# A change to a kernel

A Trainium2 kernel in Tile for eight cores. Each change is traced through the code before it is run; then its result is given, and at the end why.

## The inputs

From the reference program:

~~~python
kernel_name = 'mk_xattn_ffn_d1_seqx_r8_0e5efb'
~~~

The reference program's inputs, by name, type and shape, before any split over the cores:

~~~text
x: bfloat16 [16, 128, 256]
ctx_2048: bfloat16 [16, 128, 256]
mask_Bx1x2048_fk1: bfloat16 [16, 1, 256]
L0_xattn_Wq: bfloat16 [128, 128]
L0_xattn_bq: bfloat16 [128]
L0_xattn_Wk: bfloat16 [128, 128]
L0_xattn_bk: bfloat16 [128]
L0_xattn_Wv: bfloat16 [128, 128]
L0_xattn_bv: bfloat16 [128]
L0_ffn_w_norm: bfloat16 [256]
L0_ffn_w_gv: bfloat16 [2048, 256]
L0_ffn_w_out: bfloat16 [256, 1024]
~~~

## The kernel

This version passes the check below.

~~~python
import math
import concourse.bass as bass
import concourse.tile as tile
from concourse import mybir
from concourse.libnrt import PhysicalAddress
from concourse.replica_groups import get_dma_mask_from_physical
from concourse.masks import make_identity
BF = mybir.dt.bfloat16
F16 = mybir.dt.float16
F32 = mybir.dt.float32
ALU = mybir.AluOpType
ACTF = mybir.ActivationFunctionType
AX = mybir.AxisListType
CORES = ("core_a", "core_b", "hbm")
ALL = [list(range(8))]
EPS = 1e-5
MAGIC = 1536.0
NOK = 8 * 68 * 128 - 0.5
ISQ = 1.0 / math.sqrt(8.0)
def input_shard_spec():
    return {
        "x": (CORES, None, None),
        "ctx_2048": (CORES, None, None),
        "mask_Bx1x2048_fk1": (CORES, None, None),
        "L0_ffn_w_gv": (CORES, None),
        "L0_ffn_w_out": (None, CORES),
    }
def kernel(tc, ins, outs):
    nc = tc.nc
    out = outs[0]
    et = mybir.EngineType
    order = {et.PE, et.DVE, et.Activation, et.Pool, et.SP}
    with (
        tc.manual_schedule(engines=order),
        tc.sbuf_pool(name="const", bufs=1) as cp,
        tc.sbuf_pool(name="work", bufs=2) as wp,
        tc.sbuf_pool(name="exps", bufs=6) as ep,
        tc.psum_pool(name="pbig", bufs=2) as pb,
        tc.psum_pool(name="pmm", bufs=2) as pm,
        tc.psum_pool(name="pone", bufs=1) as p1,
    ):
        x_sb = cp.tile([128, 2, 256], BF, name="x_sb")
        c_sb = cp.tile([128, 2, 256], BF, name="c_sb")
        wq = cp.tile([128, 128], BF, name="wq")
        wk = cp.tile([128, 128], BF, name="wk")
        wv = cp.tile([128, 128], BF, name="wv")
        bq = cp.tile([128, 1], BF, name="bq")
        bk = cp.tile([128, 1], BF, name="bk")
        bv = cp.tile([128, 128], BF, name="bv")
        ms = cp.tile([128, 4], BF, name="ms")
        wn = cp.tile([128, 256], BF, name="wn")
        wgv = cp.tile([128, 2, 256], BF, name="wgv")
        wo = cp.tile([128, 2, 128], BF, name="wo")
        nc.scalar.preload_act_table_set("natural_log_exp_and_others")
        x_in = ins["x"][:, :, :].rearrange("b c t -> c b t")
        c_in = ins["ctx_2048"][:, :, :].rearrange("b c t -> c b t")
        dz = cp.tile([128, 128], BF, name="dz")
        nc.vector.memset(dz[:], 0.0)
        nc.sync.dma_start(out=x_sb[:, 0, :], in_=x_in[:, 0, :])
        nc.gpsimd.dma_start(out=c_sb[:, 0, :], in_=c_in[:, 0, :])
        nc.scalar.dma_start(out=wk[:], in_=ins["L0_xattn_Wk"][:, :])
        nc.sync.dma_start(out=wq[:], in_=ins["L0_xattn_Wq"][:, :])
        nc.scalar.dma_start(out=bk[:], in_=ins["L0_xattn_bk"][:].rearrange("(p o) -> p o", o=1))
        nc.sync.dma_start(out=bq[:], in_=ins["L0_xattn_bq"][:].rearrange("(p o) -> p o", o=1))
        nc.sync.dma_start(out=wgv[:], in_=ins["L0_ffn_w_gv"][:, :].rearrange("(k p) d -> p k d", p=128))
        nc.sync.dma_start(out=wo[:], in_=ins["L0_ffn_w_out"][:, :].rearrange("(k p) h -> p k h", p=128))
        nc.sync.dma_start(out=wv[:], in_=ins["L0_xattn_Wv"][:, :])
        nc.sync.dma_start(out=c_sb[:, 1, :], in_=c_in[:, 1, :])
        nc.sync.dma_start(out=ms[:], in_=ins["mask_Bx1x2048_fk1"][:, 0, :].rearrange("b (k p) -> p (b k)", p=128))
        nc.sync.dma_start(out=x_sb[:, 1, :], in_=x_in[:, 1, :])
        nc.sync.dma_start(out=wn[:], in_=ins["L0_ffn_w_norm"][:].partition_broadcast(128))
        nc.sync.dma_start(out=bv[:], in_=ins["L0_xattn_bv"][:].partition_broadcast(128))
        ident = cp.tile([128, 128], BF, name="ident")
        make_identity(nc, ident[:])
        pw = cp.tile([128, 4], F32, name="pw")
        nc.vector.memset(pw[:], -0.5)
        nc.vector.memset(pw[:, 1:2], 0.5)
        nc.vector.memset(pw[:, 2:3], -1.0)
        ones = cp.tile([128, 128], F32, name="ones")
        nc.vector.memset(ones[:], 2.0 ** -19)
        eps = cp.tile([128, 1], F32, name="eps")
        nc.vector.memset(eps[:], EPS)
        magic = cp.tile([128, 1], F32, name="magic")
        nc.vector.memset(magic[:], MAGIC)
        nmagic = cp.tile([128, 1], F32, name="nmagic")
        nc.vector.memset(nmagic[:], -MAGIC)
        kg = cp.tile([128, 2, 4, 256], F16, name="kg")
        wu = p1.tile([128, 512], F32, name="wu", tag="po")
        def warm(n):
            for _ in range(n):
                nc.tensor.matmul(wu[:, 0:128], dz[:], dz[:], start=True, stop=True)
        ones_bf = cp.tile([128, 128], BF, name="ones_bf")
        nc.gpsimd.memset(ones_bf[:], 1.0)
        nc.vector.memset(kg[:, 0], 0.0)
        ident16 = cp.tile([128, 128], F16, name="ident16")
        nc.vector.tensor_copy(ident16[:], ident[:])
        cen = cp.tile([128, 2, 258], F16, name="cen")
        nc.gpsimd.memset(cen[:], -1.0 / 256.0)
        for i in range(2):
            nc.gpsimd.tensor_scalar(cen[:, i, 128 * i : 128 * i + 128], ident[:], -1.0 / 256.0, None, ALU.add)
        nc.gpsimd.memset(cen[:, :, 256:257], 0.0)
        nc.gpsimd.memset(cen[:, :, 257:258], 1.0 / 256.0)
        mjf = cp.tile([128, 4], F32, name="mjf")
        nc.vector.reduce_sum(mjf[:], ident[:].rearrange("p (g j d) -> p j g d", g=4, j=4), axis=AX.XY)
        st = cp.tile([128, 2, 6], F32, name="st")
        mv = cp.tile([128, 2, 2], F32, name="mv")
        vps = cp.tile([128, 2], F32, name="vps")
        rst = cp.tile([128, 2], F32, name="rst")
        xn = cp.tile([128, 2, 256], F16, name="xn")
        wqT = cp.tile([128, 128], BF, name="wqT")
        wkT = cp.tile([128, 128], BF, name="wkT")
        wvT = cp.tile([128, 128], BF, name="wvT")
        def flip(w, wt, eng, pool=pm, tag="mm"):
            pt = pool.tile([128, 128], BF, name="pt", tag=tag)
            nc.tensor.transpose(pt[:], w[:], ident[:])
            if eng is nc.scalar:
                eng.copy(wt[:], pt[:])
            else:
                eng.tensor_copy(wt[:], pt[:])
        kf = cp.tile([128, 256], F16, name="kf")
        qm = cp.tile([128, 2, 4, 256], F16, name="qm")
        q_sb = cp.tile([128, 256], F16, name="q_sb")
        v_sb = cp.tile([128, 4, 16, 9], F16, name="v_sb")
        bq32 = cp.tile([128, 1], F32, name="bq32")
        bqj = cp.tile([128, 4], F32, name="bqj")
        bk32 = cp.tile([128, 1], F32, name="bk32")
        ms32 = cp.tile([128, 4], F32, name="ms32")
        cm = cp.tile([128, 4, 258], F16, name="cm")
        xhi = cp.tile([128, 2, 258], BF, name="xhi")
        xlo = cp.tile([128, 2, 258], BF, name="xlo")
        e16 = 16.0 * EPS / math.sqrt(1.0 + EPS)
        ehi = math.ldexp(round(math.ldexp(e16, 20)), -20)
        nc.vector.memset(xhi[:, :, 257:258], 0.0)
        nc.vector.memset(xlo[:, :, 257:258], 0.0)
        nc.vector.memset(xhi[:, :, 256:257], ehi)
        nc.vector.memset(xlo[:, :, 256:257], e16 - ehi)
        wall = cp.tile([128, 8, 512], BF, name="wall")
        wall2 = cp.tile([128, 8, 256], BF, name="wall2")
        mw = cp.tile([128, 2], F32, name="mw")
        mwe = cp.tile([128, 1], F32, name="mwe")
        wnf = cp.tile([128, 256], F32, name="wnf")
        wraw = cp.tile([128, 768], BF, name="wraw")
        wsum = cp.tile([128, 2], F32, name="wsum")
        wsall = cp.tile([128, 8, 2], F32, name="wsall")
        def k_mm(b, pool=pm, tag="mm"):
            pk = pool.tile([128, 256], F32, name="pk", tag=tag)
            nc.tensor.matmul(pk[:], wkT[:], c_sb[:, b, :], start=True, stop=True)
            return pk
        def q_mm(b, pool=pm, tag="mm"):
            pq = pool.tile([128, 256], F32, name="pq", tag=tag)
            nc.tensor.matmul(pq[:], wqT[:], xn[:, b, :], start=True, stop=True)
            return pq
        def gather(dst, src):
            with tc.collective(replica_groups=ALL, shared_outs=[dst], sems=1) as cc:
                (recv,) = cc.sems
                n = cc.remote_dma_broadcast_einops(dst, src, remote_sem=recv, repeat="R p f -> S p R f")
                cc.wait_inc(recv, n, acquire=[dst])
        def vprep_mm():
            pv = p1.tile([128, 4, 128], F32, name="pv", tag="px")
            for i in range(4):
                nc.tensor.matmul(pv[:, i, :], c_sb[:, i // 2, (i % 2) * 128 : (i % 2) * 128 + 128], wvT[:], start=True, stop=True)
            return pv
        def vprep_ev(pv):
            nc.vector.tensor_tensor(
                v_sb[:, :, :, 0:8], pv[:].rearrange("p i (h d) -> p i h d", h=16),
                ms32[:].unsqueeze(2).unsqueeze(3).broadcast_to([128, 4, 16, 8]), ALU.mult)
            nc.vector.tensor_copy(v_sb[:, :, :, 8], ms32[:].unsqueeze(2).broadcast_to([128, 4, 16]))
        def w_flip():
            pw6 = pm.tile([128, 6, 128], BF, name="pw6", tag="mm")
            for d in range(2):
                for k in range(2):
                    nc.tensor.transpose(pw6[:, 2 * d + k, :], wgv[:, k, d * 128 : d * 128 + 128], ident[:])
            for k in range(2):
                nc.tensor.transpose(pw6[:, 4 + k, :], wo[:, k, :], ident[:])
            return pw6
        thr = cp.tile([128, 2], F32, name="thr")
        nthr = cp.tile([128, 2], F32, name="nthr")
        wneg = cp.tile([128, 768], BF, name="wneg")
        wqt = cp.tile([128, 768], BF, name="wqt")
        def w_mean(pws):
            nc.tensor.matmul(pws[:], ones[:], wsall[:].rearrange("p r f -> p (r f)"), start=True, stop=True)
            tot = cp.tile([128, 2], F32, name="tot")
            nc.vector.reduce_sum(tot[:], pws[:].rearrange("p (r f) -> p f r", f=2), axis=AX.X)
            nc.vector.tensor_scalar(tot[:, 1:2], tot[:, 1:2], 2.0, None, ALU.mult)
            nc.vector.tensor_scalar(nthr[:], tot[:], EPS, -0.5, ALU.max, ALU.mult)
            nc.vector.tensor_scalar(thr[:], tot[:], EPS, 0.5, ALU.max, ALU.mult)
            nc.vector.tensor_scalar(mw[:], tot[:], EPS, None, ALU.max)
            nc.vector.tensor_scalar(mwe[:], tot[:, 0:1], EPS, EPS, ALU.max, ALU.mult)
        def w_quant(i):
            lo, hi = ((0, 512), (512, 768))[i]
            nc.vector.tensor_scalar(wneg[:, lo:hi], wraw[:, lo:hi], nthr[:, i : i + 1], -1.0, ALU.is_lt, ALU.mult)
            nc.vector.scalar_tensor_tensor(wqt[:, lo:hi], wraw[:, lo:hi], thr[:, i : i + 1], wneg[:, lo:hi], ALU.is_gt, ALU.add)
        def w_send(i):
            lo, hi = ((0, 512), (512, 768))[i]
            gather((wall, wall2)[i][:], wqt[:, lo:hi])
        okc = cp.tile([128, 68], BF, name="okc")
        okn = cp.tile([128, 1], F32, name="okn")
        okj = cp.tile([128, 68], F32, name="okj")
        flag = cp.tile([128, 1], mybir.dt.int32, name="flag")
        def check_den(b):
            r = rdens[b][:].rearrange("p t h -> p (t h)")
            c = okc[:, 32 * b : 32 * b + 32]
            lo = wp.tile([128, 32], BF, name="lo")
            nc.gpsimd.tensor_scalar(lo[:], r, 1e-35, None, ALU.is_ge)
            nc.gpsimd.tensor_scalar(c, r, 1e25, None, ALU.is_le)
            nc.gpsimd.tensor_tensor(c, c, lo[:], ALU.mult)
        def check_mask():
            one = cp.tile([128, 4], BF, name="one")
            nc.gpsimd.tensor_scalar(one[:], ms32[:], 1.0, None, ALU.is_equal)
            nc.gpsimd.tensor_scalar(okc[:, 64:68], ms32[:], 0.0, None, ALU.is_equal)
            nc.gpsimd.tensor_tensor(okc[:, 64:68], okc[:, 64:68], one[:], ALU.add)
        def check_mm(p):
            nc.tensor.matmul(p[:, 0:68], ones_bf[:], okc[:], start=True, stop=True)
            nc.scalar.activation(okj[:], p[:, 0:68], ACTF.Copy, accum_out=okn[:])
        rdens = {}
        o_all = [cp.tile([128, 8, 256], BF, name=f"o_all{b}") for b in range(2)]
        x1s = {}
        pos = {}
        es = {}
        def pv_mm(b, jp, gp, ks=(0, 1)):
            if b not in pos:
                pos[b] = p1.tile([128, 2, 16, 9], F32, name="po", tag="po")
            steps = [(k, gi, ji, t) for k in ks for gi in range(2) for ji in range(2) for t in range(2)]
            for k, gi, ji, t in steps:
                h = 4 * (2 * gp + gi) + 2 * jp + ji
                at_start = (k, gi, ji, t) == (0, 0, 0, 0) and jp + gp == 0
                at_end = (k, gi, ji, t) == (1, 1, 1, 1) and (jp, gp) == (1, 1 - b)
                nc.tensor.matmul(
                    pos[b][:, t, h, :], es[b, jp, gp, k][:, gi, ji, t * 128 : t * 128 + 128],
                    v_sb[:, 2 * b + k, h, :], start=at_start, stop=at_end)
        def pv_last(t, k):
            if k == 0:
                pool, tag = ((pm, "mm"), (pb, "big"))[t]
                pos["last", t] = pool.tile([128, 2, 2, 9], F32, name="pol", tag=tag)
            for gi in range(2):
                for ji in range(2):
                    e = es[1, 1, 1, 0][:, gi, ji, t * 128 : t * 128 + 128] if k == 0 else es["last", t][:, gi, ji, :]
                    nc.tensor.matmul(
                        pos["last", t][:, gi, ji, :], e, v_sb[:, 2 + k, 4 * (2 + gi) + 2 + ji, :],
                        start=(k + gi + ji == 0), stop=(k + gi + ji == 3))
        def x_center(b):
            m = mv[:, b, 0:1]
            nc.gpsimd.tensor_scalar(xhi[:, b, 0:256], x_sb[:, b, :], m, None, ALU.subtract)
        def x_mask(b):
            for i in (2 * b, 2 * b + 1):
                nc.vector.tensor_scalar(cm[:, i, :], cen[:, i % 2, :], ms32[:, i : i + 1], None, ALU.mult)
        def x_rest(b):
            m = mv[:, b, 0:1]
            nc.vector.scalar_tensor_tensor(xlo[:, b, 0:256], x_sb[:, b, :], m, xhi[:, b, 0:256], ALU.subtract, ALU.subtract)
        def x_add(b, parts=(0, 1, 2, 3)):
            if 0 in parts:
                x1s[b] = p1.tile([128, 258], F32, name="px", tag="px")
            px = x1s[b]
            for i, (w, r) in enumerate((
                    (ident, xhi[:, b, :]), (ident, xlo[:, b, :]), (bv, cm[:, 2 * b, :]), (bv, cm[:, 2 * b + 1, :]))):
                if i in parts:
                    nc.tensor.matmul(px[:], w[:], r, start=(i == 0), stop=False)
        def finish_attn(b):
            po = pos[b]
            rden = wp.tile([128, 2, 16], F32, name="rden")
            at = wp.tile([128, 2, 128], F16, name="at")
            rdens[b], ats[b] = rden, at
            a4 = at[:].rearrange("p t (h d) -> p t h d", h=16)
            parts = ([slice(0, 16)], [slice(0, 10), slice(12, 14)])[b]
            for hs in parts:
                nc.vector.reciprocal(rden[:, :, hs], po[:, :, hs, 8])
            for hs in parts:
                nc.vector.tensor_tensor(
                    a4[:, :, hs, :], po[:, :, hs, 0:8],
                    rden[:, :, hs].unsqueeze(3).broadcast_to([128, 2, hs.stop - hs.start, 8]), ALU.mult)
        def finish_last(t):
            pol, rden, at = pos["last", t], rdens[1], ats[1]
            r2 = rden[:, t].rearrange("p (g j) -> p g j", g=4)[:, 2:4, 2:4]
            nc.vector.reciprocal(r2, pol[:, :, :, 8])
            a4 = at[:, t].rearrange("p (g j d) -> p g j d", g=4, j=4)
            nc.vector.tensor_tensor(
                a4[:, 2:4, 2:4, :], pol[:, :, :, 0:8], r2.unsqueeze(3).broadcast_to([128, 2, 2, 8]), ALU.mult)
        def x1_mm(b):
            for t in range(2):
                nc.tensor.matmul(x1s[b][:], ats[b][:, t, :], cm[:, 2 * b + t, :], start=False, stop=(t == 1))
        ats = {}
        class Ffn:
            def __init__(self, b, tiles=None):
                self.b, self.p, self.g, self.vs = b, {}, {}, {}
                self.squared = False
                self.tiles = {} if tiles is None else tiles
            def t(self, shape, name, dt=F32):
                if name not in self.tiles:
                    self.tiles[name] = wp.tile(shape, dt, name=name)
                return self.tiles[name]
            def square_dve(self):
                px = x1s[self.b]
                st2 = self.t([128, 6], "st2")
                mv2 = self.t([128, 2], "mv2")
                nc.vector.bn_stats(st2[:], px[:, 0:256])
                nc.vector.bn_aggr(mv2[:], st2[:])
                self.z = self.t([128, 2], "z")
                nc.gpsimd.tensor_scalar(self.z[:, 0:1], mv2[:, 1:2], 1.0 + EPS, EPS * EPS, ALU.mult, ALU.add)
            def square_act(self):
                self.z = self.t([128, 2], "z")
                sq = self.t([128, 257], "sq")
                nc.scalar.activation(
                    sq[:], x1s[self.b][:, 0:257], ACTF.Square, scale=math.sqrt((1.0 + EPS) / 256.0), accum_out=self.z[:, 0:1])
                self.squared = True
            def stats(self, hooks=(lambda: None,) * 4):
                px = x1s[self.b]
                if not self.squared:
                    self.square_dve()
                self.si = self.t([128, 1], "si")
                nc.gpsimd.tensor_tensor(self.si[:], self.z[:, 0:1], pw[:, 1:2], ALU.pow)
                hooks[0]()
                xw = self.t([128, 256], "xw")
                nc.vector.tensor_tensor(xw[:], px[:, 0:256], wnf[:], ALU.mult)
                mx = self.t([128, 1], "mx")
                nc.vector.tensor_reduce(mx[:], xw[:], axis=AX.X, op=ALU.max, apply_absolute_value=True)
                hooks[1]()
                s = self.t([128, 1], "s")
                nc.vector.reciprocal(s[:], self.si[:])
                mh = self.t([128, 1], "mh")
                nc.vector.tensor_scalar(mh[:], mx[:], self.si[:], 1.0 / 127.0, ALU.max, ALU.mult)
                hooks[3]()
                ch = self.t([128, 1], "ch")
                nc.vector.reciprocal(ch[:], mh[:])
                sw = self.t([128, 1], "sw")
                nc.vector.tensor_scalar(sw[:], s[:], mwe[:], None, ALU.mult)
                self.q16 = self.t([128, 2, 128], "q16", F16)
                nc.vector.tensor_scalar(self.q16[:].rearrange("p a b -> p (a b)"), xw[:], ch[:], MAGIC, ALU.mult, ALU.add)
                self.a = self.t([128, 1], "a")
                nc.vector.tensor_scalar(self.a[:], mh[:], sw[:], None, ALU.mult)
                hooks[2]()
            def rs_(self):
                z = self.z
                nc.gpsimd.tensor_scalar(
                    z[:, 1:2], z[:, 0:1], 1.0 / (1.0 + EPS), EPS - EPS * EPS / (1.0 + EPS), ALU.mult, ALU.add)
                self.rs = self.t([128, 1], "rs")
                self.u = self.t([128, 1025], "u")
                nc.gpsimd.tensor_tensor(self.rs[:], z[:, 1:2], pw[:, 0:1], ALU.pow)
            def qflip_pe(self):
                self.pqt = pm.tile([128, 2, 128], F16, name="pqt", tag="mm")
                for d in range(2):
                    nc.tensor.transpose(self.pqt[:, d, :], self.q16[:, d, :], ident16[:])
            def qflip(self):
                self.qT = self.t([128, 2, 128], "qT", BF)
                nc.vector.tensor_scalar(self.qT[:], self.pqt[:], MAGIC, None, ALU.subtract)
            def scales(self, eng=nc.vector, steps=(0, 1, 2)):
                if 0 in steps:
                    self.rfs = self.t([128, 1], "rfs")
                    if eng is nc.vector:
                        nc.vector.reciprocal(self.rfs[:], self.a[:])
                    else:
                        eng.tensor_tensor(self.rfs[:], self.a[:], pw[:, 2:3], ALU.pow)
                if 1 in steps:
                    self.hm = self.t([128, 1], "hm")
                    eng.tensor_scalar(self.hm[:], self.a[:], mw[:, 1:2], None, ALU.mult)
                if 2 in steps:
                    eng.tensor_scalar(self.u[:, 1024:1025], self.rfs[:], EPS, None, ALU.mult)
            def base_(self, eng):
                px = x1s[self.b]
                r1 = self.t([128, 1], "r1")
                if eng is nc.scalar:
                    nc.scalar.activation(r1[:], self.rs[:], ACTF.Identity, bias=1.0, scale=1.0)
                else:
                    nc.vector.tensor_scalar(r1[:], self.rs[:], 1.0, None, ALU.add)
                nm = self.t([128, 1], "nm")
                if eng is nc.scalar:
                    nc.scalar.activation(nm[:], px[:, 257:258], ACTF.Identity, bias=mv[:, self.b, 0:1], scale=1.0)
                else:
                    nc.vector.tensor_scalar(nm[:], px[:, 257:258], mv[:, self.b, 0:1], None, ALU.add)
                self.base = self.t([128, 256], "base")
                if eng is nc.scalar:
                    nc.scalar.activation(self.base[:], px[:, 0:256], ACTF.Identity, bias=nm[:], scale=r1[:])
                else:
                    nc.vector.tensor_scalar(self.base[:], px[:, 0:256], r1[:], nm[:], ALU.mult, ALU.add)
            def gv(self, kind, n, pool, tag):
                p = pool.tile([128, 512], F32, name="pgv", tag=tag)
                self.p[kind, n] = p[:]
                r0 = 2 * n + 4 * (1 - kind)
                for d in range(2):
                    nc.tensor.matmul(
                        p[:].rearrange("p (r o) -> p r o", r=2), self.qT[:, d, :],
                        wall[:, r0 : r0 + 2, d * 256 : d * 256 + 256], start=(d == 0), stop=(d == 1))
            def gv_half(self, kind, n, h, pool, tag):
                self.p[kind, n, h] = pool.tile([128, 256], F32, name="pgh", tag=tag)[:]
                r = 2 * n + 4 * (1 - kind) + h
                for d in range(2):
                    nc.tensor.matmul(
                        self.p[kind, n, h], self.qT[:, d, :],
                        wall[:, r, d * 256 : d * 256 + 256], start=(d == 0), stop=(d == 1))
            def silu(self, n):
                self.g[n] = self.t([128, 512], f"g{n}")
                nc.scalar.activation(self.g[n][:], self.p[0, n], ACTF.Silu, scale=self.a[:])
            def silu_half(self, n, h):
                self.g[n] = self.t([128, 512], f"g{n}")
                nc.scalar.activation(self.g[n][:, 256 * h : 256 * h + 256], self.p[0, n, h], ACTF.Silu, scale=self.a[:])
            def gate(self, n, lo=0, hi=512):
                nc.vector.tensor_tensor(self.u[:, 512 * n + lo : 512 * n + hi], self.g[n][:, lo:hi], self.p[1, n][:, lo:hi], ALU.mult)
            def gate_copy(self, n):
                self.vs[n] = self.t([128, 512], f"vs{n}")
                nc.scalar.copy(self.vs[n][:], self.p[1, n])
            def gate_part(self, n, lo, hi, eng):
                eng.tensor_tensor(self.u[:, 512 * n + lo : 512 * n + hi], self.g[n][:, lo:hi], self.vs[n][:, lo:hi], ALU.mult)
            def uscale(self, between=lambda: None):
                self.muc = self.t([128, 1], "muc")
                mu = self.t([128, 1], "mu")
                nc.vector.tensor_reduce(mu[:], self.u[:], axis=AX.X, op=ALU.max, apply_absolute_value=True)
                between()
                nc.vector.tensor_scalar(self.muc[:], mu[:], 1.0 / 127.0, None, ALU.mult)
            def uinv(self, eng=nc.vector):
                self.cu = self.t([128, 1], "cu")
                if eng is nc.vector:
                    nc.vector.reciprocal(self.cu[:], self.muc[:])
                else:
                    eng.tensor_tensor(self.cu[:], self.muc[:], pw[:, 2:3], ALU.pow)
            def peek(self, ap):
                p = self.t([128, 1], "peek")
                nc.vector.tensor_copy(p[:], ap)
            def sfin(self, eng=nc.vector):
                self.sf = self.t([128, 1], "sf")
                eng.tensor_scalar(self.sf[:], self.muc[:], self.hm[:], None, ALU.mult)
            def uquant(self, lo, hi, eng):
                self.u16 = self.t([128, 1024], "u16", F16)
                src, dst = self.u[:, lo:hi], self.u16[:, lo:hi]
                if eng is nc.scalar:
                    nc.scalar.activation(dst, src, ACTF.Identity, bias=magic[:], scale=self.cu[:])
                else:
                    eng.tensor_scalar(dst, src, self.cu[:], MAGIC, ALU.mult, ALU.add)
            def uflip_pe(self, n, pool, tag):
                self.put = self.put if n else {}
                put = pool.tile([128, 4, 128], F16, name="put", tag=tag)
                for i in range(4):
                    nc.tensor.transpose(put[:, i, :], self.u16[:, 512 * n + 128 * i : 512 * n + 128 * i + 128], ident16[:])
                self.put[n] = put
            def uflip(self, n, eng):
                self.uT = self.t([128, 8, 128], "uT", BF)
                if eng is nc.scalar:
                    nc.scalar.activation(self.uT[:, 4 * n : 4 * n + 4], self.put[n][:], ACTF.Identity, bias=nmagic[:], scale=1.0)
                else:
                    nc.vector.tensor_scalar(self.uT[:, 4 * n : 4 * n + 4], self.put[n][:], MAGIC, None, ALU.subtract)
            def final_pe(self, places):
                w = 256 // len(places)
                self.pf = [pool.tile([128, w], F32, name="pf", tag=tag) for pool, tag in places]
                for n0 in (0, 4):
                    for i, pf in enumerate(self.pf):
                        for n in range(n0, n0 + 4):
                            nc.tensor.matmul(pf[:], self.uT[:, n, :], wall2[:, n, i * w : i * w + w], start=(n == 0), stop=(n == 7))
            def final(self):
                self.ob = self.t([128, 256], "ob", BF)
                w = 256 // len(self.pf)
                for i, pf in enumerate(self.pf):
                    c = slice(i * w, i * w + w)
                    nc.vector.scalar_tensor_tensor(self.ob[:, c], pf[:], self.sf[:], self.base[:, c], ALU.mult, ALU.add)
        def unit(b, jp, gp, k):
            ps = pb.tile([128, 2, 2, 256], F32, name="ps", tag="big")
            for gi in range(2):
                nc.tensor.matmul(
                    ps[:, gi], kg[:, b, 2 * gp + gi, k * 128 : k * 128 + 128],
                    qm[:, b, 2 * jp : 2 * jp + 2, :], start=True, stop=True)
            if (b, jp, gp, k) == (1, 1, 1, 1):
                for t in range(2):
                    e = ep.tile([128, 2, 2, 128], BF, name="el", tag="e")
                    nc.scalar.activation(e[:], ps[:, :, :, t * 128 : t * 128 + 128], ACTF.Exp, scale=ISQ)
                    es["last", t] = e
                return
            e = ep.tile([128, 2, 2, 256], BF, name="e", tag="e")
            nc.scalar.activation(e[:], ps[:], ACTF.Exp, scale=ISQ)
            es[b, jp, gp, k] = e
        def first_unit(between):
            e = ep.tile([128, 2, 2, 256], BF, name="e", tag="e")
            for ji, (pool, tag) in enumerate(((pb, "big"), (p1, "po"))):
                ps = pool.tile([128, 2, 256], F32, name="ps1", tag=tag)
                for g in range(2):
                    nc.tensor.matmul(ps[:, g], kg[:, 0, g, 0:128], qm[:, 0, ji, :], start=True, stop=True)
                nc.scalar.activation(e[:, :, ji, :], ps[:], ACTF.Exp, scale=ISQ)
                if ji == 0:
                    between()
            es[0, 0, 0, 0] = e
        def ln_stats(b, between=lambda: None):
            nc.vector.bn_stats(st[:, b, :], x_sb[:, b, :])
            between()
            nc.vector.bn_aggr(mv[:, b, :], st[:, b, :])
            if b == 0:
                nc.scalar.activation(vps[:, 0:1], mv[:, 0, 1:2], ACTF.Ln, bias=eps[:])
                warm(21)
                flip(wk, wkT, nc.scalar)
                warm(2)
                nc.scalar.activation(rst[:, 0:1], vps[:, 0:1], ACTF.Exp, scale=-0.5)
                return
            nc.vector.tensor_scalar(vps[:, b : b + 1], mv[:, b, 1:2], EPS, None, ALU.add)
        ln_stats(0)
        nc.vector.tensor_copy(bk32[:], bk[:])
        nc.vector.tensor_scalar(xn[:, 0, :], x_sb[:, 0, :], mv[:, 0, 0:1], rst[:, 0:1], ALU.subtract, ALU.mult)
        nc.vector.tensor_copy(bq32[:], bq[:])
        nc.gpsimd.tensor_tensor(bqj[:], mjf[:], bq32[:].broadcast_to([128, 4]), ALU.mult)
        flip(wq, wqT, nc.scalar)
        warm(1)
        pk = k_mm(0)
        pk2 = k_mm(0, pb, "big")
        pq, pq2 = q_mm(0), q_mm(0, pb, "big")
        def k_group(g, eng):
            r = slice(32 * g, 32 * g + 32)
            if eng is nc.scalar:
                eng.activation(kg[r, 0, g, :], pk2[r, :], ACTF.Identity, bias=bk32[r, :], scale=1.0)
            else:
                eng.tensor_scalar(kg[r, 0, g, :], pk[r, :], bk32[r, :], None, ALU.add)
        k_group(0, nc.scalar)
        k_group(1, nc.vector)
        nc.vector.tensor_scalar(qm[:, 0, 0, :], pq[:], bq32[:], mjf[:, 0:1], ALU.add, ALU.mult)
        nc.scalar.activation(qm[:, 0, 1, :], pq2[:], ACTF.Identity, bias=bqj[:, 1:2], scale=mjf[:, 1:2])
        wabs = cp.tile([128, 6, 128], BF, name="wabs")
        i16 = mybir.dt.int16
        nc.vector.tensor_scalar(
            wabs[:, 0:4, :].bitcast(i16), wgv[:].rearrange("p a (b c) -> p (a b) c", c=128).bitcast(i16), 0x7FFF, None, ALU.bitwise_and)
        nc.vector.tensor_scalar(wabs[:, 4:6, :].bitcast(i16), wo[:].bitcast(i16), 0x7FFF, None, ALU.bitwise_and)
        nc.gpsimd.memset(kg[:, 1], 0.0)
        warm(5)
        first_unit(lambda: flip(wv, wvT, nc.vector, p1, "px"))
        k_group(2, nc.vector)
        unit(0, 0, 0, 1)
        pw2 = p1.tile([128, 2], F32, name="pw2", tag="px")
        for i in range(6):
            nc.tensor.matmul(
                pw2[:, i // 4 : i // 4 + 1], wabs[:, i, :], ones_bf[:, 0:1], start=(i in (0, 4)), stop=(i in (3, 5)))
        k_group(3, nc.vector)
        ln_stats(1, lambda: nc.vector.tensor_copy(wsum[:], pw2[:]))
        gather(wsall[:], wsum[:])
        unit(0, 0, 1, 0)
        pv = vprep_mm()
        nc.gpsimd.tensor_tensor(rst[:, 1:2], vps[:, 1:2], pw[:, 0:1], ALU.pow)
        for j in (2, 3):
            nc.vector.tensor_scalar(qm[:, 0, j, :], pq[:], bq32[:], mjf[:, j : j + 1], ALU.add, ALU.mult)
        nc.vector.tensor_copy(ms32[:], ms[:])
        nc.vector.tensor_scalar(xn[:, 1, :], x_sb[:, 1, :], mv[:, 1, 0:1], rst[:, 1:2], ALU.subtract, ALU.mult)
        pw6 = w_flip()
        x_center(0)
        unit(0, 0, 1, 1)
        pk1 = k_mm(1)
        nc.vector.tensor_scalar(kf[:], pk1[:], bk32[:], None, ALU.add)
        for g in range(4):
            r = slice(32 * g, 32 * g + 32)
            nc.gpsimd.tensor_copy(kg[r, 1, g, :], kf[r, :])
        nc.gpsimd.tensor_scalar(wnf[:], wn[:], 1.0 / EPS, None, ALU.mult)
        vprep_ev(pv)
        unit(0, 1, 0, 0)
        pws = pm.tile([128, 16], F32, name="pws", tag="mm")
        pq1 = q_mm(1)
        nc.vector.tensor_scalar(q_sb[:], pq1[:], bq32[:], None, ALU.add)
        nc.vector.tensor_copy(wraw[:], pw6[:].rearrange("p a b -> p (a b)"))
        for j in range(2):
            nc.vector.tensor_scalar(qm[:, 1, j, :], q_sb[:], mjf[:, j : j + 1], None, ALU.mult)
        unit(0, 1, 0, 1)
        pv_mm(0, 0, 0)
        x_rest(0)
        unit(0, 1, 1, 0)
        pv_mm(0, 0, 1)
        unit(0, 1, 1, 1)
        w_mean(pws)
        w_quant(0)
        x_center(1)
        w_send(0)
        x_mask(0)
        x_add(0, (0,))
        for j in (2, 3):
            nc.vector.tensor_scalar(qm[:, 1, j, :], q_sb[:], mjf[:, j : j + 1], None, ALU.mult)
        unit(1, 0, 0, 0)
        pv_mm(0, 1, 0)
        unit(1, 0, 0, 1)
        pv_mm(0, 1, 1)
        finish_attn(0)
        w_quant(1)
        x_mask(1)
        unit(1, 0, 1, 0)
        x_add(0, (1, 2))
        unit(1, 0, 1, 1)
        x_add(0, (3,))
        x1_mm(0)
        f0, f1 = Ffn(0), Ffn(1)
        f0.stats((lambda: None, lambda: x_rest(1), lambda: None, lambda: None))
        f0.rs_()
        check_mask()
        check_den(0)
        f0.base_(nc.vector)
        unit(1, 1, 0, 0)
        pv_mm(1, 0, 0)
        unit(1, 1, 0, 1)
        pv_mm(1, 0, 1)
        unit(1, 1, 1, 0)
        w_send(1)
        unit(1, 1, 1, 1)
        f0.qflip_pe()
        f0.qflip()
        pv_mm(1, 1, 0)
        finish_attn(1)
        pv_last(0, 0)
        pv_last(1, 0)
        x_add(1, (0, 1))
        pv_last(0, 1)
        finish_last(0)
        x_add(1, (2, 3))
        pv_last(1, 1)
        finish_last(1)
        f0.gv(0, 0, pm, "mm")
        x1_mm(1)
        nc.scalar.preload_act_table_set("silu_and_others")
        f1.square_act()
        f0.silu(0)
        f0.gv(1, 0, pb, "big")
        f0.gate_copy(0)
        f0.gv(0, 1, pb, "big")
        f0.silu(1)
        f0.gv(1, 1, pm, "mm")
        f1.stats((
            lambda: (f0.scales(steps=(0,)), f1.rs_(), f0.gate_part(0, 0, 512, nc.gpsimd)),
            lambda: None,
            lambda: f0.scales(steps=(2,)),
            lambda: None))
        f0.gate(1, 0, 320)
        f1.base_(nc.scalar)
        wu = p1.tile([128, 512], F32, name="wu2", tag="po")
        warm(14)
        f1.qflip_pe()
        f1.qflip()
        f0.gate(1, 320, 512)
        f1.gv(0, 0, pb, "big")
        f1.silu(0)
        f1.gv_half(0, 1, 0, pb, "big")
        f1.silu_half(1, 0)
        f1.gv(1, 0, pm, "mm")
        f1.gv_half(0, 1, 1, p1, "px")
        f1.silu_half(1, 1)
        f1.scales(nc.gpsimd, (0, 2))
        check_den(1)
        f1.gv(1, 1, pm, "mm")
        f0.uscale(lambda: f1.peek(f1.g[0][:, 0:1]))
        f1.peek(f1.u[:, 1024:1025])
        f0.uinv()
        f1.gate(0)
        f0.uquant(0, 256, nc.gpsimd)
        f0.uquant(256, 512, nc.scalar)
        f0.uquant(512, 768, nc.gpsimd)
        f0.uquant(768, 1024, nc.scalar)
        f0.scales(nc.gpsimd, (1,))
        f1.scales(nc.gpsimd, (1,))
        f0.sfin(nc.gpsimd)
        f1.gate(1)
        warm(12)
        f0.uflip_pe(0, pm, "mm")
        f0.uflip(0, nc.scalar)
        warm(4)
        f0.uflip_pe(1, pb, "big")
        f0.uflip(1, nc.scalar)
        warm(4)
        check_mm(wu)
        f0.final_pe([(pm, "mm")])
        f1.uscale()
        f1.uinv()
        f1.uquant(0, 512, nc.vector)
        f1.uquant(512, 1024, nc.scalar)
        f0.final()
        f1.uflip_pe(0, pb, "big")
        f1.uflip_pe(1, pm, "mm")
        f1.uflip(0, nc.vector)
        f1.uflip(1, nc.scalar)
        f1.sfin()
        f1.final_pe([(pb, "big"), (pm, "mm")])
        f1.final()
        def slow_attn(b, mrow):
            pk = k_mm(b)
            k32 = wp.tile([128, 256], F32, name="k32")
            nc.vector.tensor_scalar(k32[:], pk[:], bk32[:], None, ALU.add)
            pq = q_mm(b)
            q32 = wp.tile([128, 256], F32, name="q32")
            nc.vector.tensor_scalar(q32[:], pq[:], bq32[:], None, ALU.add)
            pv = pm.tile([128, 2, 128], F32, name="pv", tag="mm")
            for i in range(2):
                nc.tensor.matmul(pv[:, i, :], c_sb[:, b, i * 128 : i * 128 + 128], wvT[:], start=True, stop=False)
                nc.tensor.matmul(pv[:, i, :], ones_bf[0:1, :], bv[0:1, :], start=False, stop=True)
            v32 = wp.tile([128, 2, 128], F32, name="v32")
            nc.vector.tensor_copy(v32[:], pv[:])
            pms = pm.tile([128, 256], F32, name="pms", tag="mm")
            nc.tensor.matmul(pms[:], ones_bf[0:1, :], mrow[0:1, b, :], start=True, stop=True)
            m2 = wp.tile([128, 2, 256], F32, name="m2")
            neg = wp.tile([128, 2, 256], F32, name="neg")
            for t in range(2):
                nc.vector.tensor_scalar(m2[:, t, :], pms[:], ms32[:, 2 * b + t : 2 * b + t + 1], None, ALU.mult)
                nc.vector.tensor_scalar(neg[:, t, :], m2[:, t, :], -1.0, 1e6, ALU.add, ALU.mult)
            at = wp.tile([128, 2, 128], F16, name="at")
            for h in range(16):
                qh = wp.tile([128, 256], F32, name="qh")
                nc.vector.tensor_scalar(qh[:], q32[:], hind[:, h : h + 1], None, ALU.mult)
                for t in range(2):
                    pd = pm.tile([128, 256], F32, name="pd", tag="mm")
                    nc.tensor.matmul(pd[:], qh[:, t * 128 : t * 128 + 128], k32[:], start=True, stop=True)
                    d = wp.tile([128, 256], F32, name="d")
                    nc.vector.scalar_tensor_tensor(d[:], pd[:], ISQ, m2[:, t, :], ALU.mult, ALU.mult)
                    nc.vector.tensor_tensor(d[:], d[:], neg[:, t, :], ALU.add)
                    nmax = wp.tile([128, 1], F32, name="nmax")
                    nc.vector.tensor_reduce(nmax[:], d[:], axis=AX.X, op=ALU.max)
                    nc.vector.tensor_scalar(nmax[:], nmax[:], -1.0, None, ALU.mult)
                    ex = wp.tile([128, 256], F32, name="ex")
                    den = wp.tile([128, 1], F32, name="den")
                    nc.scalar.activation(ex[:], d[:], ACTF.Exp, bias=nmax[:], accum_out=den[:])
                    nc.vector.tensor_tensor(ex[:], ex[:], m2[:, t, :], ALU.mult)
                    nc.vector.reciprocal(den[:], den[:])
                    pe = pm.tile([128, 2, 128], F32, name="pe", tag="mm")
                    for k in range(2):
                        nc.tensor.transpose(pe[:, k, :], ex[:, k * 128 : k * 128 + 128], ident32[:])
                    eT = wp.tile([128, 2, 128], F32, name="eT")
                    nc.vector.tensor_copy(eT[:], pe[:])
                    pa = pm.tile([128, 8], F32, name="pa", tag="mm")
                    for k in range(2):
                        nc.tensor.matmul(pa[:], eT[:, k, :], v32[:, k, 8 * h : 8 * h + 8], start=(k == 0), stop=(k == 1))
                    nc.vector.tensor_scalar(at[:, t, 8 * h : 8 * h + 8], pa[:], den[:], None, ALU.mult)
            x_add(b, (0, 1))
            for t in range(2):
                nc.tensor.matmul(x1s[b][:], at[:, t, :], cen[:, t, :], start=False, stop=(t == 1))
        okall = cp.tile([128, 8, 1], F32, name="okall")
        with tc.collective(replica_groups=ALL, shared_outs=[o_all[0][:], o_all[1][:], okall[:]], sems=3) as cc:
            n_ok = cc.remote_dma_broadcast_einops(okall[:], okn[:], remote_sem=cc.sems[2], repeat="R p f -> S p R f")
            for arm in tc.SwitchCoreId([et.Pool, et.SP], n=128):
                me = int(arm) % 128
                chip = [PhysicalAddress.from_phys(me - me % 8 + p, node_id=arm.node_id_4) for p in range(8)]
                rank = arm.logical % 8
                (root,) = [pa for pa in chip if pa.to_logical() == arm.logical - rank]
                for b, f in enumerate((f0, f1)):
                    cc.remote_dma(
                        o_all[b][:, rank, :], f.ob[:], remote_sem=cc.sems[b], pid=root.pnc, routing_id=root.rid,
                        dma_engine_mask=get_dma_mask_from_physical(me, root.phys))
                    if rank == 0:
                        n = sum(get_dma_mask_from_physical(pa.phys, me).bit_count() for pa in chip)
                        cc.wait_inc(cc.sems[b], n, acquire=[o_all[b][:]])
                        nc.sync.dma_start(out=out[:, :, :].rearrange("(r b) c t -> b c r t", b=2)[b], in_=o_all[b][:])
            cc.wait_inc(cc.sems[2], n_ok, acquire=[okall[:]])
        oksum = cp.tile([128, 1], F32, name="oksum")
        nc.vector.reduce_sum(oksum[:], okall[:].rearrange("p r f -> p (r f)"), axis=AX.X)
        nc.vector.tensor_scalar(flag[:], oksum[:], NOK, None, ALU.is_lt)
        bad = nc.values_load(flag[0:1, 0:1], min_val=0, max_val=1)
        o_slow = [cp.tile([128, 8, 256], BF, name=f"o_slow{b}") for b in range(2)]
        with tc.If(bad, preferred_fallthrough_block=False):
            mrow = cp.tile([1, 2, 256], BF, name="mrow")
            nc.sync.dma_start(out=mrow[:], in_=ins["mask_Bx1x2048_fk1"][:, :, :].rearrange("b o t -> o b t"))
            hind = cp.tile([128, 16], F32, name="hind")
            nc.vector.reduce_sum(hind[:], ident[:].rearrange("p (h d) -> p h d", h=16), axis=AX.X)
            ident32 = cp.tile([128, 128], F32, name="ident32")
            nc.vector.tensor_copy(ident32[:], ident[:])
            for b, f in enumerate((f0, f1)):
                slow_attn(b, mrow)
                s = Ffn(b, f.tiles)
                s.stats()
                s.rs_()
                s.base_(nc.vector)
                s.qflip_pe()
                s.qflip()
                s.scales()
                for n in range(2):
                    s.gv(0, n, pm, "mm")
                    s.gv(1, n, pm, "mm")
                    s.silu(n)
                    s.gate(n)
                s.uscale()
                s.uinv()
                for n in range(2):
                    s.uquant(512 * n, 512 * n + 512, nc.vector)
                    s.uflip_pe(n, pm, "mm")
                    s.uflip(n, nc.vector)
                s.sfin()
                s.final_pe([(pm, "mm")])
                s.final()
                gather(o_slow[b][:], s.ob[:])
                nc.sync.dma_start(out=out[:, :, :].rearrange("(r b) c t -> b c r t", b=2)[b], in_=o_slow[b][:])
~~~

## The check

Each version is built for the chip and then run in the instruction-level simulator with its race detector on. The run must end, and the outputs must be finite and agree with the reference within bounds. A version can fail by a data race, a semaphore race, a deadlock, NaN or inf, wrong values, a read of memory that it has not written, or a refusal by the build. The simulator fills memory that was never written with NaN and refuses most reads of bytes that still belong to an earlier tile. Tile gives a tile its slot at its first write; tiles of one tag take their slots in the order in which the code first writes them, while other ready work may be reordered; a deadlock over slots is found when the kernel is built.

## Change 1, to the kernel above

~~~diff
--- before.py
+++ after.py
@@ -186,9 +186,11 @@
             nc.vector.tensor_scalar(thr[:], tot[:], EPS, 0.5, ALU.max, ALU.mult)
             nc.vector.tensor_scalar(mw[:], tot[:], EPS, None, ALU.max)
             nc.vector.tensor_scalar(mwe[:], tot[:, 0:1], EPS, EPS, ALU.max, ALU.mult)
+        def w_negative(i):
+            lo, hi = ((0, 512), (512, 768))[i]
+            nc.vector.tensor_scalar(wneg[:, lo:hi], wraw[:, lo:hi], nthr[:, i : i + 1], -1.0, ALU.is_lt, ALU.mult)
         def w_quant(i):
             lo, hi = ((0, 512), (512, 768))[i]
-            nc.vector.tensor_scalar(wneg[:, lo:hi], wraw[:, lo:hi], nthr[:, i : i + 1], -1.0, ALU.is_lt, ALU.mult)
             nc.vector.scalar_tensor_tensor(wqt[:, lo:hi], wraw[:, lo:hi], thr[:, i : i + 1], wneg[:, lo:hi], ALU.is_gt, ALU.add)
         def w_send(i):
             lo, hi = ((0, 512), (512, 768))[i]
@@ -554,6 +556,7 @@
         pv_mm(0, 0, 1)
         unit(0, 1, 1, 1)
         w_mean(pws)
+        w_negative(0)
         w_quant(0)
         x_center(1)
         w_send(0)
@@ -566,7 +569,6 @@
         unit(1, 0, 0, 1)
         pv_mm(0, 1, 1)
         finish_attn(0)
-        w_quant(1)
         x_mask(1)
         unit(1, 0, 1, 0)
         x_add(0, (1, 2))
@@ -574,7 +576,7 @@
         x_add(0, (3,))
         x1_mm(0)
         f0, f1 = Ffn(0), Ffn(1)
-        f0.stats((lambda: None, lambda: x_rest(1), lambda: None, lambda: None))
+        f0.stats((lambda: None, lambda: x_rest(1), lambda: w_negative(1), lambda: w_quant(1)))
         f0.rs_()
         check_mask()
         check_den(0)
~~~

### Trace

1. Diff in order.
 - `w_negative(i)` is new. It holds the DVE `tensor_scalar` that writes `wneg[:, lo:hi]` from `wraw` and `nthr`.
 - `w_quant(i)` keeps only the `scalar_tensor_tensor` that reads `wraw`, `thr`, `wneg` and writes `wqt`.
 - `w_negative(0)` goes directly before `w_quant(0)`.
 - The `w_quant(1)` call after `finish_attn(0)` is removed.
 - The `f0.stats` hook tuple changes: indices 2 and 3 become `w_negative(1)` and `w_quant(1)`.
 No PSUM tag, shape, or explicit semaphore changes. All buffers come from the `const` pool with bufs=1.

2. Half 0: `w_mean(pws)` writes `nthr` and `thr`. Then `w_negative(0)` writes `wneg[:, 0:512]`, and `w_quant(0)` reads `wneg[:, 0:512]` and writes `wqt[:, 0:512]`. These are the same two instructions in the same order as before the split. `w_send(0)` reads `wqt[:, 0:512]` after them. Nothing is altered in effect here.

3. Operands: neither instruction changes form. Each runs on DVE over SBUF, with a `[128, 1]` fp32 pointer scalar starting at partition 0. `wraw` and `wneg` start at partition 0 too, so the two-input quadrant hazard of the Trainium skill's VectorE page does not arise. Legality is unaffected.

4. Does the later place of `w_quant(1)` still precede its consumer? `w_send(1)` stands after `unit(1, 1, 1, 0)`, which comes after `f0.stats(...)`, so `wqt[:, 512:768]` is written before it is sent. `wraw` is written once, from `pw6`, long before. `thr` and `nthr` are not rewritten between. That question closes on the position of `w_send(1)`.

5. Does the order inside `stats` match the tuple order? The tuple is (none, `x_rest(1)`, `w_negative(1)`, `w_quant(1)`) at indices 0, 1, 2, 3. The body runs as follows:
 - `hooks[0]()` after `si`;
 - `hooks[1]()` after the `mx` reduction, which is `x_rest(1)`;
 - `reciprocal(s)`, then `tensor_scalar(mh)`, then `hooks[3]()`, which is `w_quant(1)`;
 - `ch`, `sw`, `q16`, `a`, then `hooks[2]()`, which is `w_negative(1)`.
 The calls run 0, 1, 3, 2. So `w_quant(1)` is issued five DVE instructions ahead of `w_negative(1)`: itself, then four others, then the write.

6. Does anything else write `wneg[:, 512:768]` first? `wneg` is allocated by `wneg = cp.tile([128, 768], BF, name="wneg")` with no memset. Its only writer is the line inside `w_negative`. Call 0 covers columns 0 to 511. Call 1 covers 512 to 767. No other line names `wneg`. So at `w_quant(1)` those 256 columns (512 bytes per partition) have no writer.

7. Could scheduling move the write ahead? `tc.manual_schedule(engines=order)` lists DVE, and both instructions are DVE. The dependency that the code expresses is a write after a read: the later `w_negative(1)` must wait for the earlier `w_quant(1)`. That orders the pair the wrong way for the data and also means there is no race between them. The wrong order therefore holds on every schedule.

8. What do the bytes hold? The tile belongs to the `const` pool with bufs=1 and has its own name, so no earlier tile shares its tag. The bytes are unwritten memory, which the simulator fills with NaN. `scalar_tensor_tensor` computes `(wraw > thr) + wneg`, so NaN would go into `wqt[:, 512:768]`, then through `w_send(1)` into `wall2`, and through `final_pe` into the outputs.

9. Remaining places: in the slow path `s.stats()` uses the default hooks of four empty functions, so it calls neither function. `x_rest(1)` stays at index 1 and still follows `x_center(1)`. The DVE neighbours of the hooks, `ch` and `mh`, touch no `wneg` or `wqt` bytes. No added hang appears: the broadcast `gather` still has its source and its wait.

10. Weighing: one fault, certain on every schedule. `w_quant(1)` runs as `hooks[3]` and reads `wneg[:, 512:768]` before `hooks[2]` writes it. The first thing met is the read of never-written memory; NaN on the way to the output is its consequence and ranks second as a label. The forecast is a failure by a read of unwritten memory.

Verdict before the run: it reads memory that it has not written, or goes out of bounds (chance of passing: 2 in 100).

### Result

The version read memory that it had not written, or went out of bounds.

~~~text
concourse.bass_interp.WorkerFailure: Worker process crashed during simulation: 1 (exit code 1), 2 (exit code 1), 5 (exit code 1)
Worker 1 raised RuntimeError: Attempt to read data for sbuf tensor wneg_208 (id: 59) accessed memory that's uninitialized
(The other workers' errors are in this exception's `raised`, and on stderr.)
~~~

## Trying a fix

Step 5 of the trace found this fault, and step 6 the missing writer. The message's tensor wneg_208 is the tile `wneg`; workers 1, 2 and 5 crashed, and the quoted text is worker 1's. `stats` calls `hooks[3]()` before `hooks[2]()`, so the tuple needs `w_negative(1)` at index 3 and `w_quant(1)` at index 2.

~~~diff
--- before.py
+++ after.py
@@ -577,5 +577,5 @@
         x1_mm(0)
         f0, f1 = Ffn(0), Ffn(1)
-        f0.stats((lambda: None, lambda: x_rest(1), lambda: w_negative(1), lambda: w_quant(1)))
+        f0.stats((lambda: None, lambda: x_rest(1), lambda: w_quant(1), lambda: w_negative(1)))
         f0.rs_()
         check_mask()
~~~

With the two entries exchanged, `w_negative(1)` writes `wneg[:, 512:768]` after `mh`, and `w_quant(1)` reads it after `a`, still ahead of `w_send(1)`. Both run on the Vector engine, with `wraw`, `thr` and `nthr` written long before and no slot changed. No instruction is added. The remaining risk is a second fault hidden by the early crash, such as a wait cycle from the later send, and it looks small. Chance of passing: 95 in 100.

The patched version passed the check.

The pass confirms that the exchanged tuple entries let the write of `wneg[:, 512:768]` precede its read, and that no further fault shows in the check; it was not run on a chip. The patch cures the fault and adds no wait beyond the data's own. It gives up only the tuple's original order; the split and both late places stay. Exchanging the two calls inside `stats` is another place to mend.

## Why change 1 failed

A write traced after a read becomes a write-after-read and cannot supply it. The rule comes from Tile's dependency tracking and the traced order, and the result agrees. Before the change, `w_quant` held both instructions, the write directly ahead of its read, so no order of calls could part them.

A chip would be harmed too (not run): the read would take whatever those SBUF bytes hold, and the resulting `wqt` would be sent to all cores.

The trace in hindsight. The forecast was right. Step 5 decided it, by reading the call order 0, 1, 3, 2 from the body of `stats` instead of the tuple, and its recount holds. Step 6 has one false sentence, "No other line names `wneg`": the `scalar_tensor_tensor` in `w_quant` names it too, as a read operand. No other line writes it, so the conclusion stands. The result settles that the read is refused before the NaN of step 8 can travel; that path was not run. The patched version leaves the call order in `stats` as it was and passes, which bears out step 5.

To carry over. When one step is split into a producer and a consumer passed as callbacks, check the order in which the callee invokes the slots, not the order of the tuple, and find the first writer of the exact columns read.
